# A change to a kernel

A Trainium2 kernel in raw Bass. Each change is traced through the code before it is run; then its result is given, and at the end why.

## The inputs

From the reference program:

~~~python
kernel_name = 'mk_conv_seq_d2_conv_nchw512_367a32'
~~~

The reference program's inputs, by name, type and shape:

~~~text
x: float32 [8, 512, 32, 32]
L0_conv_gn1_scale: float32 [512]
L0_conv_gn1_bias: float32 [512]
L0_conv_w_qkv: float32 [1536, 512]
L0_conv_b_qkv: float32 [1536]
L0_conv_w_proj: float32 [512, 512]
L0_conv_b_proj: float32 [512]
L0_conv_gn2_scale: float32 [512]
L0_conv_gn2_bias: float32 [512]
L1_conv_v_qkv: float32 [1536, 512]
L1_conv_g_qkv: float32 [1536]
L1_conv_v_out: float32 [512, 512]
L1_conv_g_out: float32 [512]
~~~

## The kernel

This version passes the check below. Parts that the changes do not touch are left out, as marked.

~~~python
import concourse.bass as bass
from concourse import mybir
from contextlib import ExitStack
B, C, N = 8, 512, 1024
HEADS = 8
CH = C // HEADS
P = 128
KB = C // P
NT = N // P
HALF = 512
PAIRS = HEADS // 2
UNITS0 = HEADS * 2
UNITS = UNITS0 + 2
STEPS0 = 4 * UNITS0
GN_EPS = 1e-5
RMS_EPS = 1e-4
RES = 2.0 ** -0.5
f32 = mybir.dt.float32
f32r = mybir.dt.float32r
# ... lines 20 to 44 stand in the diff
    ctx = ExitStack()
    with ctx:
# ... lines 47 to 50 left out
        def sem(name):
            return ctx.enter_context(nc.semaphore(name))
        d_wv = nc.dram_tensor("d_wv", [P, 4096], f32)
        d_wp = nc.dram_tensor("d_wp", [P, 4096], f32)
        d_qk = nc.dram_tensor("d_qk", [PAIRS, P, 2048], f32)
# ... lines 56 to 58 left out
        X = sb("X", [P, KB, N])
        XA = sb("XA", [P, KB, N])
        HH = sb("HH", [P, KB, N], f32r)
        HL = sb("HL", [P, KB, N], f32r)
        VT = sb("VT", [P, NT, N], f32r)
        ST = sb("ST", [P, 10, N], f32r)
        PB = sb("PB", [P, 8, N])
        PT = sb("PT", [P, 4, 2, HALF], f32r)
        W = [sb("W0", [P, 4096], f32r), sb("W1", [P, 4096], f32r)]
# ... lines 68 to 70 left out
        ones = sb("ones", [P, P])
# ... lines 72 to 74 left out
        mv = small[:, 48:56].rearrange("p (k s) -> p k s", k=KB)
        gmean, dev, wvar = small[:, 56:60], small[:, 60:64], small[:, 64:68]
        veps, rstd, coefA = small[:, 68:72], small[:, 72:76], small[:, 76:80]
        coefT, coefB = small[:, 80:84], small[:, 84:88]
# ... lines 79 to 83 left out
        bq, bk, bv = vec[:, 0:4], vec[:, 4:8], vec[:, 8:12]
        gs1, gb1, gs2, gb2, bp = (vec[:, 12 + 4 * i:16 + 4 * i] for i in range(5))
        g_l1 = vec[:, 32:48]
# ... lines 87 to 97 stand in the diff
            return ST[:, 6 + 2 * kind + part, :]
        w_full = [w[:, :].rearrange("p (h k n) -> p h k n", h=2, k=KB) for w in W]
        def w_qk(pair):
            w = W[1 if pair < 2 else 0][:, 2048 * (pair % 2):2048 * (pair % 2) + 2048]
            return w.rearrange("p (h k n) -> p h k n", h=2, k=KB)
# ... lines 103 to 118 left out
        s_dve_step = sem("dve_step")
        s_expo_set = sem("s_expo_set")
        s_const_set = sem("const_set")
        s_x_next = sem("x_next")
# ... lines 123 to 128 left out
        s_stack_a = sem("stack_a")
        s_stack_b = sem("stack_b")
        s_out_done = sem("out_done")
        s_big_full = sem("big_full")
        s_big_hi = sem("big_hi")
        s_v_ready = sem("v_ready")
        s_nat_ready = sem("nat_ready")
# ... lines 136 to 140 left out
        s_exp_done = sem("exp_done")
# ... lines 142 to 144 left out
        s_a_done = sem("a_done")
        s_a_hi = sem("a_hi")
        s_a_lo = sem("a_lo")
        s_a_lo_last = sem("s_a_lo_last")
        s_pr_ready = sem("pr_ready")
        s_gn_mean = sem("gn_mean")
# ... lines 151 to 161 stand in the diff
        s_r_ready = sem("r_ready")
        s_y_ready = sem("y_ready")
# ... lines 164 to 170 left out
        ld_qk = [sem(f"ld_qk{i}") for i in range(PAIRS)]
# ... lines 172 to 181 left out
        def product_parts(i):
            k = i % KB
            if i // KB == 0:
                return [(slice(0, HALF), 1.0)]
# ... lines 186 to 193 stand in the diff
            eng.sem_inc(s_waited, 1)
        def src_x(b):
            return x[b].rearrange("(k p) n -> p k n", p=P)
        @block.sync
        def _(sp):
# ... lines 199 to 213 left out
            for i in range(2):
                sp.dma_start(XA[:, i, :], wqk_t[2 + i]).then_inc(s_in_l0, 16)
            sp.wait_ge(s_split_lo, 6)
            sp.dma_start(d_wv[:], W[0][:].bitcast(f32)).then_inc(s_stored_l0, 16)
            sp.dma_start(d_wp[:], W[1][:].bitcast(f32)).then_inc(s_stored_l0, 16)
# ... lines 219 to 221 left out
            sp.dma_start(XA[:], src_x(0)).then_inc(s_x_next, 16)
            for i, dst in enumerate((d_u, d_m, d_g)):
                sp.wait_ge(s_prod_lo, KB * (i + 1))
                sp.dma_start(dst[:], product_stage(i).bitcast(f32)).then_inc(s_stored_l1, 16)
# ... lines 226 to 235 stand in the diff
                    own_wait(sp)
                moves = [("q", 64 * head, 0, 0), ("q", 64 - 64 * head, 0, 1)]
                moves += [("kh", q, 1, 0) for q in (0, 64)] + [("kl", q, 1, 1) for q in (0, 64)]
                for kind, to, what, part in moves:
                    sp.dma_start(stack(kind, head)[to:to + 64, :].bitcast(f32),
                                 unstacked(what, part)[rows, :].bitcast(f32))\
                      .then_inc(s_stack, 16)
# ... lines 243 to 256 stand in the diff
                stack_head(b, 1, 0)
                sp.dma_start(W[1][:].bitcast(f32), d_wp[:]).then_inc(s_ld_wp, 16)
# ... lines 259 to 262 left out
                sp.dma_start(W[0][:].bitcast(f32), d_g[:]).then_inc(s_ld_g, 16)
                stack_head(b, 3, 1)
                sp.wait_ge(s_big_full, big_count(b, ("proj", KB - 1)))
# ... lines 266 to 279 stand in the diff
                for j in range(8):
                    sp.wait_ge(s_y_out, b * 8 + j + 1 + CREDIT)
                    own_wait(sp)
                    c, e = j // 4, j % 4
                    sp.dma_start(out[b].rearrange("(k p) n -> p k n", p=P)[:, e, HALF * c:HALF * c + HALF],
                                 X[:, e, HALF * c:HALF * c + HALF]).then_inc(s_out_done, 16)
# ... lines 286 to 288 left out
        def _(pe):
            mm = nc.tensor.matmul
            def split_product(dst, stat, mov, ks):
                n, i = 3 * len(ks), 0
                for k in ks:
                    for sp_, mp_ in ((0, 0), (0, 1), (1, 0)):
                        last = mm(dst, stat(sp_, k), mov(mp_, k), start=(i == 0), stop=(i == n - 1))
                        i += 1
                return last
            def group_means(n, tile, operand, ready):
                pe.wait_ge(ready, n)
                mm(tile[:, 0:KB], gavg[:], operand, start=True, stop=True).then_inc(s_big_full, 1)
# ... lines 301 to 317 left out
            for i in range(KB):
# ... lines 319 to 322 left out
                last.then_inc(s_big_full, 1)
            pe.wait_ge(s_in_vec, 48)
            pe.wait_ge(s_prod_lo, SETUP_BIG - 1)
            group_means(1, big[0], mv[:, :, 0], s_gn_mean)
            pe.wait_ge(s_prod_lo, SETUP_BIG)
            group_means(1, big[1], wvar, s_gn_var)
# ... lines 329 to 338 stand in the diff
                        pe.wait_ge(reader, b * per + k + (2 if kind in ("gna", "gnb") else 1))
                    else:
                        pe.wait_ge(s_gn_veps, 2 * b + 1)
# ... lines 342 to 361 stand in the diff
                        pe.wait_ge(s_p_norm, b * 72 + 4 * u + 4)
                    if n >= 2:
                        pe.wait_ge(s_pt_ready, b * 144 + n - 1)
                    for t in range(4):
                        last = nc.tensor.transpose(tps[n % 2][:, P * t:P * t + P],
                                                   PB[:, 4 * (u % 2) + t, P * s:P * s + P], ident[:])
                    last.then_inc(s_t_full, 1)
                def values0(n):
# ... lines 370 to 376 stand in the diff
                        else:
                            pe.wait_ge(s_a_done, b * 16 + u - 1)
                    pe.wait_ge(s_pt_ready, b * 144 + n + 1)
                    for part in range(2):
# ... lines 381 to 384 left out
                def scores0(u, tb):
                    head = u // 2 % 2
                    if tb == 0 and u % 2 == 0:
                        pe.wait_ge((s_stack_a, s_stack_b)[head], (b * PAIRS + u // 4 + 1) * 96)
                    t = released(("s", 4 * u + tb))
                    tok = P * (4 * (u % 2) + tb)
                    for half in range(2):
                        cols = slice(HALF * half, HALF * half + HALF)
                        for i, kind in enumerate(("kh", "kl")):
                            last = mm(t[:, cols], stack("q", head)[:, tok:tok + P], stack(kind, head)[:, cols],
# ... lines 395 to 413 stand in the diff
                    if n > 0:
                        values0(n - 2)
                        values0(n - 1)
# ... lines 417 to 426 stand in the diff
                                last = mm(t[:, cols], w_full[1][:, wp, k, P * o:P * o + P], (HH, HL)[ap][:, k, cols],
                                          start=(k == 0 and i == 0), stop=(k == PAIRS - 1 and i == 2))
                    return last
# ... lines 430 to 437 stand in the diff
                    project_out(released(("proj", o)), o, range(PAIRS)).then_inc(s_big_full, 1)
                group_means(2 * b + 2, released(("gna", 0)), mv[:, :, 0], s_gn_mean)
                group_means(2 * b + 2, released(("gnb", 0)), wvar, s_gn_var)
# ... lines 441 to 446 stand in the diff
                    last.then_inc(s_big_full, 1)
                def project_vp(s):
                    t = released(("u", s))
                    split_product(t[:, 0:HALF], lambda h, k: (HH, HL)[h][:, k, P * s:P * s + P],
# ... lines 451 to 467 stand in the diff
                pe.wait_ge(s_ld_u, b * 16 + 16)
                for s in range(3):
                    project_vp(s)
                t = released(("r", 0))
                pe.wait_ge(s_diag_ready, b + 1)
                for half in range(2):
                    cols = slice(HALF * half, HALF * half + HALF)
                    last = mm(t[:, cols], ones[:], PB[:, 0, cols], start=True, stop=True)
                last.then_inc(s_big_full, 1)
                for s in range(3, NT):
                    project_vp(s)
                def scores1(i):
                    t = released(("s1", i))
                    for half in range(2):
                        cols = slice(HALF * half, HALF * half + HALF)
# ... lines 483 to 505 left out
                for c in range(2):
# ... lines 507 to 525 stand in the diff
            each_batch(pe, body)
        @block.scalar
        def _(act):
            act_fn = nc.scalar.activation
# ... lines 530 to 542 left out
            def product_hi(i):
# ... lines 544 to 546 left out
                for cols, factor in product_parts(i):
                    at = HALF * (i % KB)
# ... lines 549 to 556 left out
            act.wait_ge(s_q_scaled, PAIRS)
# ... lines 558 to 562 left out
            def norm_hi(n):
                for k in range(KB):
                    act.wait_ge(s_hn_f, n * 4 + k + 1)
                    act_fn(HH[:, k, :], XA[:, k, :], ACT.Copy).then_inc(s_hn_hi, 1)
# ... lines 567 to 586 stand in the diff
                    act.wait_ge(s_row_max, b * 64 + 4 * u + tb + 1)
                    i = 4 * (u % 2) + tb
                    act_fn(PB[:, i, :], t[:], ACT.Exp, bias=negmax[:, i:i + 1], accum_out=rowsum[:, i:i + 1])\
                        .then_inc(s_exp_done, 1)
                def pt_hi(u, s):
                    n = 8 * u + s
                    act.wait_ge(s_t_full, b * 144 + n + 1)
                    act_fn(pt_slot(u, s)[:, 0, :], tps[n % 2][:], ACT.Copy).then_inc(s_pt_hi, 1)
                def corr(u):
                    act.wait_ge(s_o_full, b * 24 + u + 1 + CREDIT)
                    if u:
# ... lines 598 to 616 stand in the diff
                    if tb == 2 and u >= 2:
# ... lines 618 to 638 stand in the diff
                    act_fn(ST[:, k, :], t[:], ACT.Copy).then_inc(s_big_hi, 1)
                act.wait_ge(s_diag_ready, b + 1)
                for s in range(NT):
                    t = full(("u", s))
                    act_fn(VT[:, s, 0:HALF], t[:, 0:HALF], ACT.Copy, scale=rcol[:, s:s + 1])\
                        .then_inc(s_big_hi, 1)
                def exps1(i):
                    act.wait_ge(s_neg_ready, b * 8 + i + 1)
                    act_fn(PB[:, i, :], PB[:, i, :], ACT.Exp, bias=negmax[:, i:i + 1], scale=rcol[:, i:i + 1],
                           accum_out=rowsum[:, i:i + 1]).then_inc(s_exp_done, 1)
                for i in range(4):
                    exps1(i)
                for c in range(2):
                    for tb in range(4):
                        pt_hi(UNITS0 + c, 2 * tb)
# ... lines 654 to 661 stand in the diff
            nc.gpsimd.memset(expo[:, 0:8], 0.5)
# ... lines 663 to 671 left out
            def group_rstd(n):
                pool.wait_ge(s_gn_veps, n)
                nc.gpsimd.tensor_tensor(rstd, veps, expo[:, 8:12], ALU.pow).then_inc(s_gn_rstd, 1)
            group_rstd(1)
            def body(b, last_batch):
                def normalise(n):
                    i = n % 8
                    pool.wait_ge(s_recip_done, b * 72 + n + 1)
# ... lines 680 to 712 stand in the diff
            V = nc.vector
            links = [0, 0]
            def link(instruction):
                instruction.then_inc(s_dve_step, 1)
                links[1] += 1
                dve.wait_ge(s_dve_step, links[0] + links[1])
            dve.sem_inc(s_y_out, CREDIT)
            dve.wait_ge(s_in_vec, 48)
            for n, rows in ((1, range(8, 12)), (2, range(0, 8))):
                dve.wait_ge(s_norm_pow, n)
                cols = slice(rows.start, rows.stop)
# ... lines 724 to 728 left out
            def product_lo(i):
                dve.wait_ge(s_prod_hi, i + 1)
                for cols, factor in product_parts(i):
                    at = HALF * (i % KB)
# ... lines 733 to 752 left out
            for i in range(PAIRS):
                dve.wait_ge(s_split_hi, i + 3)
                V.tensor_tensor(VT[:, 2 * i + 1, :], XA[:, (2, 3, 0, 1)[i], :], VT[:, 2 * i, :].bitcast(f32),
                                ALU.subtract).then_inc(s_split_lo, 1)
            for i in range(KB, 2 * KB):
                product_lo(i)
            def channel_stats(k):
                V.bn_stats(stats[:, k, 0:6], XA[:, k, 0:HALF])
                link(V.bn_stats(stats[:, k, 6:12], XA[:, k, HALF:N]))
                own_wait(dve)
                return V.bn_aggr(mv[:, k, :], stats[:, k, :])
            def group_var(tile, full_at):
                dve.wait_ge(s_big_full, full_at)
                link(V.tensor_copy(gmean, tile[:, 0:KB]))
# ... lines 767 to 785 stand in the diff
                     .then_inc(s_hn_ready, 1)
            dve.wait_ge(s_x_next, 16)
            for k in range(KB):
                last = channel_stats(k)
            last.then_inc(s_gn_mean, 1)
            for i in range(2 * KB, SETUP_BIG):
# ... lines 792 to 815 stand in the diff
                    dve.wait_ge(s_big_full, at(("s", 4 * u + tb)))
                    V.tensor_reduce(negmax[:, i:i + 1], tile(("s", 4 * u + tb))[:], axis=AX.X, op=ALU.max,
                                    negate=True).then_inc(s_row_max, 1)
                def recip(u, tb):
                    i = 4 * (u % 2) + tb
                    dve.wait_ge(s_exp_done, b * 72 + 4 * u + tb + 1)
                    V.reciprocal(rinv[:, i:i + 1], rowsum[:, i:i + 1]).then_inc(s_recip_done, 1)
                def pt_lo(u, s):
                    n = 8 * u + s
                    dve.wait_ge(s_pt_hi, b * 144 + n + 1)
                    V.tensor_tensor(pt_slot(u, s)[:, 1, :], tps[n % 2][:], pt_slot(u, s)[:, 0, :].bitcast(f32),
                                    ALU.subtract).then_inc(s_pt_ready, 1)
                def head_out(u):
                    dve.wait_ge(s_corr_done, b * 16 + u + 1)
                    r = slice(64 * (u // 2 % 2), 64 * (u // 2 % 2) + 64)
                    pair, c = u // 4, u % 2
# ... lines 832 to 880 stand in the diff
                     .then_inc(s_y_ready, 1)
                def vp_lo(s):
                    dve.wait_ge(s_big_hi, hi_count(b, ("u", s)))
# ... lines 884 to 888 left out
                dve.wait_ge(s_big_full, at(("sum", 0)))
# ... lines 890 to 910 left out
                    V.tensor_tensor_reduce(out=PB[:, i, :], in0=tile(("s1", i))[:], in1=RB[:], scale=1.0,
                                           scalar=NEG, op0=ALU.mult, op1=ALU.max,
                                           accum_out=rowmax1[:, i:i + 1]).then_inc(s_s1_ready, 1)
                def recip1(i):
                    dve.wait_ge(s_exp_done, b * 72 + 64 + i + 1)
                    V.reciprocal(rinv[:, i:i + 1], rowsum[:, i:i + 1]).then_inc(s_recip_done, 1)
                def layer_out(j):
                    c, e = j // 4, j % 4
                    dve.wait_ge(s_o_full, b * 24 + UNITS0 + j + 1 + CREDIT)
                    xs = X[:, e, HALF * c:HALF * c + HALF]
                    V.scalar_tensor_tensor(xs, ops[j % 2][:], wscale[:, 12 + e:13 + e], xs, ALU.mult, ALU.add)\
                     .then_inc(s_y_out, 1)
                for i in range(4):
# ... lines 924 to 964 stand in the diff
def kernel(**inputs):
# ... lines 966 to 998 left out
~~~

## The check

Each version is built for the chip and then run in the instruction-level simulator with its race detector on. The run must end, and the outputs must be finite and agree with the reference within bounds. A version can fail by a data race, a semaphore race, a deadlock, NaN or inf, wrong values, a read of memory that it has not written, or a refusal by the build. The simulator fills memory that was never written with NaN and refuses most reads of bytes that still belong to an earlier tile.

## Change 1, to the kernel above

~~~diff
--- before.py
+++ after.py
@@ -20,25 +20,33 @@
 ACT = mybir.ActivationFunctionType
 ALU = mybir.AluOpType
 AX = mybir.AxisListType
-BIG = [("v", 0), ("v", 1), ("qk", 0), ("qk", 1), ("v", 2), ("v", 3), ("v", 4)]
+QK_STEPS = (5, 7, 9, 11)
+def qk_part(step):
+    if step % 16 in QK_STEPS and step < STEPS0 - 16:
+        return 4 * (step // 16 + 1) + QK_STEPS.index(step % 16)
+    return None
+def a_parts(step):
+    return [divmod(i, 2) for i, at in enumerate(A_STEPS) if at == step]
+A_STEPS = (47, 49, 51, 53, 57, 60)
+BIG = [("v", 0)] + [("qk", j) for j in range(4)] + [("v", 1), ("v", 2), ("v", 3)]
 for _step in range(STEPS0):
-    if _step % 16 in (4, 8) and _step < STEPS0 - 16:
-        BIG.append(("qk", 2 * (_step // 16 + 1) + (_step % 16 - 4) // 4))
+    if qk_part(_step) is not None:
+        BIG.append(("qk", qk_part(_step)))
     BIG.append(("s", _step))
-    if _step < 3:
-        BIG.append(("v", 5 + _step))
 BIG += [("proj", k) for k in range(KB)] + [("gna", 0), ("gnb", 0)] + [("g", k) for k in range(KB)]
 BIG += [("y", 0), ("y", 1), ("sum", 0), ("y", 2), ("y", 3), ("u", 0), ("u", 1), ("u", 2), ("r", 0)]
-BIG += [("u", s) for s in range(3, NT)] + [("s1", t) for t in range(8)] + [("gna", 1), ("gnb", 1)]
+BIG += [("u", s) for s in range(3, NT)] + [("s1", t) for t in range(5)]
+BIG += [("gna", 1), ("s1", 5), ("gnb", 1), ("s1", 6), ("s1", 7)]
 NBIG = len(BIG)
 assert NBIG % 2 == 0
 HI = [key for key in BIG if key[0] in ("v", "qk", "y", "u")]
-BIG_AT = {name: i for i, name in enumerate(BIG)}
+BIG_LAST = [key for key in BIG if key not in (("gna", 1), ("gnb", 1))]
 SETUP_BIG = 3 * KB
 BIG_BASE = SETUP_BIG + 2
-DVE_LINKS = 23
+DVE_LINKS = 24
 SCALE0 = float(CH) ** -0.5
 SCALE1 = float(C) ** -0.5
+XC_PARTS = [(0, slice(0, HALF)), (0, slice(HALF, N))] + [(k, slice(0, N)) for k in range(1, KB)]
 LAG = 5
 CREDIT = 1
 def build(nc, x, wv_t, wp_t, wqk_t, v_qkv, v_out, wo_t, vecs, consts, out):
@@ -87,11 +95,15 @@
         big = [ps("big0", N), ps("big1", N)]
         tps = [ps("tps0", HALF), ps("tps1", HALF)]
         ops = [ps("ops0", HALF), ps("ops1", HALF)]
-        PT1 = W[1][:, :].rearrange("p (s h n) -> p s h n", s=4, h=2)
+        PT1 = W[1][:, 2048:4096].rearrange("p (s h n) -> p s h n", s=2, h=2)
         def pt_slot(u, s):
             if u < UNITS0:
                 return PT[:, s % 4, :, :]
-            return PT[:, s, :, :] if s < 4 else PT1[:, s - 4, :, :]
+            if s < 4:
+                return PT[:, s, :, :]
+            return ST[:, s + 4, :].rearrange("p (h n) -> p h n", h=2) if s < 6 else PT1[:, s - 6, :, :]
+        def v_heads(i):
+            return VT[:, 2 * i:2 * i + 2, :].rearrange("p t n -> p (t n)").rearrange("p (q x d) -> p q x d", x=4, d=CH)
         def stack(kind, head):
             return ST[:, {"q": 0, "kh": 2, "kl": 4}[kind] + head, :]
         def unstacked(kind, part):
@@ -151,11 +163,13 @@
         s_gn_var = sem("gn_var")
         s_gn_veps = sem("gn_veps")
         s_gn_rstd = sem("gn_rstd")
+        s_coef_b = sem("coef_b")
         s_res_sum = sem("res_sum")
         s_xc_ready = sem("xc_ready")
         s_xc_hi = sem("xc_hi")
         s_xc_lo = sem("xc_lo")
         s_prod_ready = sem("prod_ready")
+        s_prod_sum = sem("prod_sum")
         s_ms_done = sem("ms_done")
         s_rms_done = sem("rms_done")
         s_diag_ready = sem("diag_ready")
@@ -186,8 +200,10 @@
             if i // KB == 1:
                 return [(slice(0, HALF), SCALE1)]
             return [(slice(P * k, P * k + P), 1.0)] + ([(slice(P * k + P, HALF), 2.0)] if k < KB - 1 else [])
+        def big_at(b, key):
+            return (BIG_LAST if isinstance(b, int) else BIG).index(key)
         def big_count(b, key):
-            return BIG_BASE + b * NBIG + BIG_AT[key] + 1
+            return BIG_BASE + b * NBIG + big_at(b, key) + 1
         def hi_count(b, key):
             return b * len(HI) + HI.index(key) + 1
         def own_wait(eng):
@@ -226,10 +242,11 @@
             sp.wait_ge(s_stored_l0, 96)
             sp.wait_ge(s_stored_l1, 48)
             sp.dma_start(W[0][:].bitcast(f32), d_wv[:]).then_inc(s_ld_wv, 16)
+            sp.dma_start(w_qk(0).rearrange("p h k n -> p (h k n)").bitcast(f32), d_qk[0]).then_inc(ld_qk[0], 16)
             def stack_head(b, pair, head):
                 rows = slice(64 * head, 64 * head + 64)
                 s_stack = (s_stack_a, s_stack_b)[head]
-                sp.wait_ge(s_nat_ready, b * 8 + 2 * pair + 2)
+                sp.wait_ge(s_nat_ready, b * 16 + 4 * pair + 4)
                 own_wait(sp)
                 if pair:
                     sp.wait_ge(s_big_full, big_count(b, ("s", 16 * (pair - 1) + 8 * head + 7)))
@@ -243,14 +260,13 @@
             def body(b, last):
                 sp.wait_ge(s_o_full, b * 24 + CREDIT)
                 own_wait(sp)
-                for i in (0, 1):
-                    sp.dma_start(w_qk(i).rearrange("p h k n -> p (h k n)").bitcast(f32), d_qk[i]).then_inc(ld_qk[i], 16)
+                sp.dma_start(w_qk(1).rearrange("p h k n -> p (h k n)").bitcast(f32), d_qk[1]).then_inc(ld_qk[1], 16)
                 stack_head(b, 0, 0)
                 stack_head(b, 0, 1)
                 sp.wait_ge(s_out_done, (b * 8 + CREDIT) * 16)
                 own_wait(sp)
                 sp.dma_start(X[:], src_x(b)).then_inc(s_x_res, 16)
-                sp.wait_ge(s_big_full, big_count(b, ("v", NT - 1)))
+                sp.wait_ge(s_big_full, big_count(b, ("v", NT // 2 - 1)))
                 own_wait(sp)
                 for i in (2, 3):
                     sp.dma_start(w_qk(i).rearrange("p h k n -> p (h k n)").bitcast(f32), d_qk[i]).then_inc(ld_qk[i], 16)
@@ -266,14 +282,18 @@
                 own_wait(sp)
                 sp.dma_start(W[1][:].bitcast(f32), d_m[:]).then_inc(s_ld_m, 16)
                 if not last:
-                    sp.wait_ge(s_xc_ready, b * KB + KB)
-                    sp.wait_ge(s_xc_hi, b * KB + KB)
+                    sp.wait_ge(s_xc_ready, (b + 1) * len(XC_PARTS))
+                    sp.wait_ge(s_xc_hi, (b + 1) * len(XC_PARTS))
                     own_wait(sp)
                     sp.dma_start(XA[:], src_x(b + 1)).then_inc(s_x_next, 16)
                 sp.wait_ge(s_big_full, big_count(b, ("g", KB - 1)))
                 own_wait(sp)
                 sp.dma_start(W[0][:].bitcast(f32), d_u[:]).then_inc(s_ld_u, 16)
                 if not last:
+                    sp.wait_ge(s_big_full, big_count(b, ("y", KB - 1)))
+                    own_wait(sp)
+                    sp.dma_start(w_qk(0).rearrange("p h k n -> p (h k n)").bitcast(f32), d_qk[0])\
+                      .then_inc(ld_qk[0], 16)
                     sp.wait_ge(s_big_full, big_count(b, ("u", NT - 1)))
                     own_wait(sp)
                     sp.dma_start(W[0][:].bitcast(f32), d_wv[:]).then_inc(s_ld_wv, 16)
@@ -329,10 +349,10 @@
             pe.wait_ge(s_const_set, 1)
             def body(b, last_batch):
                 def released(key):
-                    i = BIG_AT[key]
+                    i = big_at(b, key)
                     if i >= 2:
-                        kind, k = BIG[i - 2]
-                        reader, per = {"v": (s_v_ready, 8), "qk": (s_nat_ready, 8), "s": (s_exp_done, 72),
+                        kind, k = (BIG_LAST if last_batch else BIG)[i - 2]
+                        reader, per = {"v": (s_v_ready, 4), "qk": (s_nat_ready, 16), "s": (s_exp_done, 72),
                                        "proj": (s_pr_ready, 4), "gna": (s_gn_var, 2), "gnb": (s_gn_veps, 2),
                                        "g": (s_prod_ready, 4), "sum": (s_ms_done, 1), "r": (s_r_ready, 1),
                                        "y": (s_y_ready, 4), "u": (s_vp_ready, 8), "s1": (s_s1_ready, 8)}[kind]
@@ -342,20 +362,21 @@
                     return big[i % 2]
                 pe.wait_ge(s_hn_ready, b * KB + KB)
                 pe.wait_ge(s_ld_wv, b * 16 + 16)
-                def project_v(s):
-                    t = released(("v", s))
-                    split_product(t[:, 0:HALF], lambda h, k: (HH, HL)[h][:, k, P * s:P * s + P],
-                                  lambda h, k: w_full[0][:, h, k, :], range(KB)).then_inc(s_big_full, 1)
+                def project_v(i):
+                    t = released(("v", i))
+                    for s in (2 * i, 2 * i + 1):
+                        last = split_product(t[:, HALF * (s % 2):HALF * (s % 2) + HALF],
+                                             lambda h, k: (HH, HL)[h][:, k, P * s:P * s + P],
+                                             lambda h, k: w_full[0][:, h, k, :], range(KB))
+                    last.then_inc(s_big_full, 1)
                 def project_qk(j):
-                    pair, what = j // 2, j % 2
-                    if what == 0:
+                    pair, what, half = j // 4, j % 4 // 2, j % 2
+                    if j % 4 == 0:
                         pe.wait_ge(ld_qk[pair], b * 16 + 16)
                     t = released(("qk", j))
-                    for half in range(2):
-                        cols = slice(HALF * half, HALF * half + HALF)
-                        last = split_product(t[:, cols], lambda h, k: w_qk(pair)[:, h, k, P * what:P * what + P],
-                                             lambda h, k: (HH, HL)[h][:, k, cols], range(KB))
-                    last.then_inc(s_big_full, 1)
+                    cols = slice(HALF * half, HALF * half + HALF)
+                    split_product(t[:, 0:HALF], lambda h, k: w_qk(pair)[:, h, k, P * what:P * what + P],
+                                  lambda h, k: (HH, HL)[h][:, k, cols], range(KB)).then_inc(s_big_full, 1)
                 def transposes(u, s):
                     n = 8 * u + s
                     if s == 0:
@@ -370,7 +391,7 @@
                     u, s = n // 8, n % 8
                     if s == 0:
                         if u == 0:
-                            pe.wait_ge(s_v_ready, b * 8 + 8)
+                            pe.wait_ge(s_v_ready, b * 4 + 4)
                             pe.wait_ge(s_y_out, b * 8 + CREDIT)
                         elif u == 1:
                             pe.wait_ge(s_y_out, b * 8 + CREDIT)
@@ -395,19 +416,16 @@
                                       start=(i == 0), stop=(i == 1))
                     last.then_inc(s_big_full, 1)
                 project_v(0)
-                project_v(1)
-                project_qk(0)
-                project_qk(1)
-                for s in (2, 3, 4):
-                    project_v(s)
+                for j in range(4):
+                    project_qk(j)
+                for i in (1, 2, 3):
+                    project_v(i)
                 for step in range(STEPS0 + LAG):
                     u, tb, n = step // 4, step % 4, 2 * (step - LAG)
-                    if step % 16 in (4, 8) and step < STEPS0 - 16:
-                        project_qk(2 * (step // 16 + 1) + (step % 16 - 4) // 4)
+                    if qk_part(step) is not None:
+                        project_qk(qk_part(step))
                     if step < STEPS0:
                         scores0(u, tb)
-                    if step < 3:
-                        project_v(5 + step)
                     if n >= 0:
                         transposes(n // 8, n % 8)
                         transposes(n // 8, n % 8 + 1)
@@ -417,10 +435,13 @@
                 values0(8 * UNITS0 - 2)
                 values0(8 * UNITS0 - 1)
                 pe.wait_ge(s_ld_wp, b * 16 + 16)
-                pe.wait_ge(s_a_hi, b * 4 + 3)
-                pe.wait_ge(s_a_lo, b * 3 + 3)
+                pe.wait_ge(s_a_hi, b * 8 + 6)
+                pe.wait_ge(s_a_lo, b * 6 + 6)
                 def project_out(t, o, pairs):
                     for half in range(2):
+                        if o == 0 and pairs == [PAIRS - 1]:
+                            pe.wait_ge(s_a_hi, b * 8 + 7 + half)
+                            pe.wait_ge(s_a_lo_last, b * 2 + 1 + half)
                         cols = slice(HALF * half, HALF * half + HALF)
                         for k in pairs:
                             for i, (wp, ap) in enumerate(((0, 0), (0, 1), (1, 0))):
@@ -430,8 +451,6 @@
                 tiles = [released(("proj", o)) for o in range(2)]
                 for o in range(2):
                     project_out(tiles[o], o, range(PAIRS - 1))
-                pe.wait_ge(s_a_hi, b * 4 + 4)
-                pe.wait_ge(s_a_lo_last, b + 1)
                 for o in range(2):
                     project_out(tiles[o], o, [PAIRS - 1]).then_inc(s_big_full, 1)
                 for o in (2, 3):
@@ -441,6 +460,10 @@
                 def from_x1(kind, k, slot, blocks=range(KB)):
                     t = released((kind, k))
                     for half in range(2):
+                        if kind == "g" and (k or half):
+                            pe.wait_ge(s_xc_lo, b * len(XC_PARTS) + k + 2)
+                        elif kind == "g":
+                            pe.wait_ge(s_xc_lo, b * len(XC_PARTS) + 1)
                         cols = slice(HALF * half, HALF * half + HALF)
                         last = split_product(t[:, cols], lambda h, j: w_full[slot][:, h, j, P * k:P * k + P],
                                              lambda h, j: (HH, HL)[h][:, j, cols], blocks)
@@ -451,17 +474,14 @@
                                   lambda h, k: w_full[0][:, h, k, :], range(KB)).then_inc(s_big_full, 1)
                 pe.wait_ge(s_ld_g, b * 16 + 16)
                 for k in range(KB):
-                    pe.wait_ge(s_xc_lo, b * 4 + k + 1)
                     from_x1("g", k, 0, range(k + 1))
                 pe.wait_ge(s_ld_m, b * 16 + 16)
                 from_x1("y", 0, 1)
                 from_x1("y", 1, 1)
                 t = released(("sum", 0))
-                pe.wait_ge(s_prod_ready, b * 4 + 4)
+                pe.wait_ge(s_prod_sum, b + 1)
                 for s in range(NT):
-                    for k in range(KB):
-                        last = mm(t[:, s:s + 1], PB[:, 4 + k, P * s:P * s + P], ones[:, 0:1],
-                                  start=(k == 0), stop=(k == KB - 1))
+                    last = mm(t[:, s:s + 1], PB[:, 4, P * s:P * s + P], ones[:, 0:1], start=True, stop=True)
                 last.then_inc(s_big_full, 1)
                 from_x1("y", 2, 1)
                 from_x1("y", 3, 1)
@@ -507,19 +527,19 @@
                     for tb in range(4):
                         if c == 0:
                             scores1(4 + tb)
+                            if tb == 0 and not last_batch:
+                                group_means(2 * b + 3, released(("gna", 1)), mv[:, :, 0], s_gn_mean)
+                            if tb == 1 and not last_batch:
+                                group_means(2 * b + 3, released(("gnb", 1)), wvar, s_gn_var)
                         transposes(UNITS0 + c, 2 * tb)
                         transposes(UNITS0 + c, 2 * tb + 1)
                         if tb:
                             for s in (2 * tb - 2, 2 * tb - 1):
                                 values1(c, 0, s)
                                 values1(c, 1, s)
-                    if c == 0 and not last_batch:
-                        group_means(2 * b + 3, released(("gna", 1)), mv[:, :, 0], s_gn_mean)
                     for s in (6, 7):
                         values1(c, 0, s)
                         values1(c, 1, s)
-                    if c == 1 and not last_batch:
-                        group_means(2 * b + 3, released(("gnb", 1)), wvar, s_gn_var)
                     for e in (2, 3):
                         for s in range(8):
                             values1(c, e, s)
@@ -567,20 +587,20 @@
             norm_hi(0)
             def body(b, last_batch):
                 def full(key):
-                    i = BIG_AT[key]
-                    act.wait_ge(s_big_full, BIG_BASE + b * NBIG + i + 1)
-                    return big[i % 2]
-                def v_hi(s):
-                    t = full(("v", s))
-                    act_fn(VT[:, s, :].rearrange("p (q x d) -> p q x d", q=PAIRS, x=4)[:, :, 0:4:3, :],
-                           t[:, 0:HALF].rearrange("p (q x d) -> p q x d", q=PAIRS, x=2), ACT.Copy)\
+                    act.wait_ge(s_big_full, big_count(b, key))
+                    return big[big_at(b, key) % 2]
+                def v_hi(i):
+                    t = full(("v", i))
+                    act_fn(v_heads(i)[:, :, 0:4:3, :], t[:, :].rearrange("p (q x d) -> p q x d", x=2, d=CH), ACT.Copy)\
                         .then_inc(s_big_hi, 1)
                 def qk_hi(j):
                     t = full(("qk", j))
-                    if j >= 2:
-                        act.wait_ge(s_stack_a, (b * PAIRS + j // 2) * 96)
-                        act.wait_ge(s_stack_b, (b * PAIRS + j // 2) * 96)
-                    act_fn(unstacked(j % 2, 0), t[:], ACT.Identity, bias=(bq, bk)[j % 2][:, j // 2:j // 2 + 1])\
+                    pair, what, half = j // 4, j % 4 // 2, j % 2
+                    if pair:
+                        act.wait_ge(s_stack_a, (b * PAIRS + pair) * 96)
+                        act.wait_ge(s_stack_b, (b * PAIRS + pair) * 96)
+                    act_fn(unstacked(what, 0)[:, HALF * half:HALF * half + HALF], t[:, 0:HALF], ACT.Identity,
+                           bias=(bq, bk)[what][:, pair:pair + 1])\
                         .then_inc(s_big_hi, 1)
                 def exps(u, tb):
                     t = full(("s", 4 * u + tb))
@@ -598,19 +618,19 @@
                         act.wait_ge(s_a_done, b * 16 + u)
                     lo, to = ((64, 0), (0, 64))[u // 2 % 2]
                     act_fn(RB[to:to + 64, 0:HALF], ops[u % 2][lo:lo + 64, :], ACT.Copy).then_inc(s_corr_done, 1)
-                def a_hi(pair):
-                    act.wait_ge(s_a_done, b * 16 + 4 * pair + 4)
-                    act_fn(HH[:, pair, :], XA[:, pair, :], ACT.Copy).then_inc(s_a_hi, 1)
+                def a_hi(pair, half):
+                    act.wait_ge(s_a_done, b * 16 + 4 * pair + half + 3)
+                    cols = slice(HALF * half, HALF * half + HALF)
+                    act_fn(HH[:, pair, cols], XA[:, pair, cols], ACT.Copy).then_inc(s_a_hi, 1)
                 v_hi(0)
-                v_hi(1)
-                qk_hi(0)
-                qk_hi(1)
-                for s in (2, 3, 4):
-                    v_hi(s)
+                for j in range(4):
+                    qk_hi(j)
+                for i in (1, 2, 3):
+                    v_hi(i)
                 for step in range(STEPS0 + LAG):
                     u, tb, n = step // 4, step % 4, 2 * (step - LAG)
-                    if step % 16 in (4, 8) and step < STEPS0 - 16:
-                        qk_hi(2 * (step // 16 + 1) + (step % 16 - 4) // 4)
+                    if qk_part(step) is not None:
+                        qk_hi(qk_part(step))
                     if n >= 0:
                         pt_hi(n // 8, n % 8)
                         pt_hi(n // 8, n % 8 + 1)
@@ -618,21 +638,22 @@
                         corr(u - 2)
                     if step < STEPS0:
                         exps(u, tb)
-                    if step < 3:
-                        v_hi(5 + step)
-                    if tb == 3 and 13 <= u < 16:
-                        a_hi(u - 13)
+                    for part in a_parts(step):
+                        a_hi(*part)
+                a_hi(3, 0)
                 corr(UNITS0 - 1)
-                a_hi(3)
+                a_hi(3, 1)
                 for o in range(KB):
                     t = full(("proj", o))
                     if o == 0:
-                        act.wait_ge(s_a_lo, b * 3 + 3)
-                        act.wait_ge(s_a_lo_last, b + 1)
+                        act.wait_ge(s_a_lo, b * 6 + 6)
+                        act.wait_ge(s_a_lo_last, b * 2 + 2)
                     act_fn(XA[:, o, :], t[:], ACT.Identity, bias=bp[:, o:o + 1]).then_inc(s_pr_ready, 1)
-                for k in range(KB):
-                    act.wait_ge(s_res_sum, b * 4 + k + 1)
-                    act_fn(HH[:, k, :], XA[:, k, :], ACT.Identity, bias=coefB[:, k:k + 1], scale=RES)\
+                for i, (k, cols) in enumerate(XC_PARTS):
+                    act.wait_ge(s_res_sum, b * len(XC_PARTS) + i + 1)
+                    if i == 0:
+                        act.wait_ge(s_coef_b, b + 1)
+                    act_fn(HH[:, k, cols], XA[:, k, cols], ACT.Identity, bias=coefB[:, k:k + 1], scale=RES)\
                         .then_inc(s_xc_hi, 1)
                 for k in range(KB):
                     t = full(("y", k))
@@ -654,8 +675,8 @@
                         pt_hi(UNITS0 + c, 2 * tb + 1)
                         if c == 0:
                             exps1(4 + tb)
-                if not last_batch:
-                    norm_hi(b + 1)
+                    if c == 0 and not last_batch:
+                        norm_hi(b + 1)
             each_batch(act, body)
         @block.gpsimd
         def _(pool):
@@ -680,33 +701,36 @@
                     own_wait(pool)
                     nc.gpsimd.tensor_scalar(PB[:, i, :], PB[:, i, :], rinv[:, i:i + 1], 1.0, ALU.mult, ALU.mult)\
                       .then_inc(s_p_norm, 1)
-                def a_lo(pair):
-                    pool.wait_ge(s_a_hi, b * 4 + pair + 1)
-                    nc.gpsimd.tensor_tensor(HL[:, pair, :], XA[:, pair, :], HH[:, pair, :].bitcast(f32),
+                def a_lo(pair, half):
+                    pool.wait_ge(s_a_hi, b * 8 + 2 * pair + half + 1)
+                    cols = slice(HALF * half, HALF * half + HALF)
+                    nc.gpsimd.tensor_tensor(HL[:, pair, cols], XA[:, pair, cols], HH[:, pair, cols].bitcast(f32),
                                             ALU.subtract).then_inc(s_a_lo, 1)
                 for n in range(4 * UNITS0):
                     normalise(n)
-                    if n % 4 == 2 and n // 4 in (14, 15):
-                        a_lo(n // 4 - 14)
-                a_lo(2)
+                    for part in a_parts(n):
+                        a_lo(*part)
                 group_rstd(2 * b + 2)
-                for k in range(KB):
-                    pool.wait_ge(s_res_sum, b * 4 + k + 1)
+                pool.wait_ge(s_coef_b, b + 1)
+                for i, (k, cols) in enumerate(XC_PARTS):
+                    pool.wait_ge(s_res_sum, b * len(XC_PARTS) + i + 1)
                     own_wait(pool)
-                    nc.gpsimd.tensor_scalar(X[:, k, :], XA[:, k, :], RES, coefB[:, k:k + 1], ALU.mult, ALU.add)\
+                    nc.gpsimd.tensor_scalar(X[:, k, cols], XA[:, k, cols], RES, coefB[:, k:k + 1], ALU.mult, ALU.add)\
                       .then_inc(s_xc_ready, 1)
                 pool.wait_ge(s_ms_done, b + 1)
                 nc.gpsimd.tensor_tensor(rms, mean_sq, expo[:, 0:8], ALU.pow).then_inc(s_rms_done, 1)
                 for i in range(8):
+                    if i == 4:
+                        normalise(64 + 3)
+                        if not last_batch:
+                            group_rstd(2 * b + 3)
                     pool.wait_ge(s_s1_ready, b * 8 + i + 1)
                     own_wait(pool)
                     nc.gpsimd.tensor_scalar(negmax[:, i:i + 1], rowmax1[:, i:i + 1], rcol[:, i:i + 1], -1.0,
                                             ALU.mult, ALU.mult).then_inc(s_neg_ready, 1)
-                    if i:
+                    if i and i != 4:
                         normalise(64 + i - 1)
                 normalise(71)
-                if not last_batch:
-                    group_rstd(2 * b + 3)
             each_batch(pool, body)
         @block.vector
         def _(dve):
@@ -767,19 +791,18 @@
                 link(V.tensor_tensor(dev, mv[:, :, 0], gmean, ALU.subtract))
                 link(V.tensor_tensor(dev, dev, dev, ALU.mult))
                 V.tensor_tensor(wvar, dev, mv[:, :, 1], ALU.add).then_inc(s_gn_var, 1)
-            def group_coefs(n, tile, full_at, scale, bias, times):
+            def group_coefs(n, tile, full_at, scale, bias):
                 dve.wait_ge(s_big_full, full_at)
                 V.tensor_scalar(veps, tile[:, 0:KB], GN_EPS, None, ALU.add).then_inc(s_gn_veps, 1)
                 dve.wait_ge(s_gn_rstd, n)
                 link(V.tensor_tensor(coefA, rstd, scale, ALU.mult))
                 link(V.tensor_tensor(coefT, gmean, coefA, ALU.mult))
-                link(V.tensor_tensor(coefB, bias, coefT, ALU.subtract))
-                if times != 1.0:
-                    link(V.tensor_scalar(coefB, coefB, times, None, ALU.mult))
-            def norm_split(n):
+                return V.tensor_tensor(coefB, bias, coefT, ALU.subtract)
+            def norm_f32():
                 for k in range(KB):
                     V.tensor_scalar(XA[:, k, :], XA[:, k, :], coefA[:, k:k + 1], coefB[:, k:k + 1],
                                     ALU.mult, ALU.add).then_inc(s_hn_f, 1)
+            def norm_lo(n):
                 for k in range(KB):
                     dve.wait_ge(s_hn_hi, n * 4 + k + 1)
                     V.tensor_tensor(HL[:, k, :], XA[:, k, :], HH[:, k, :].bitcast(f32), ALU.subtract)\
@@ -792,24 +815,28 @@
                 product_lo(i)
             dve.wait_ge(s_gn_mean, 1)
             group_var(big[0], SETUP_BIG + 1)
-            group_coefs(1, big[1], SETUP_BIG + 2, gs1, gb1, 1.0)
-            norm_split(0)
+            link(group_coefs(1, big[1], SETUP_BIG + 2, gs1, gb1))
+            norm_f32()
+            norm_lo(0)
             links_before = links[1]
             def body(b, last_batch):
                 links[0], links[1] = links_before + b * DVE_LINKS, 0
                 def at(key):
                     return big_count(b, key)
                 def tile(key):
-                    return big[BIG_AT[key] % 2]
-                def v_lo(s):
-                    dve.wait_ge(s_big_hi, hi_count(b, ("v", s)))
-                    v = VT[:, s, :].rearrange("p (q x d) -> p q x d", q=PAIRS, x=4)
-                    V.tensor_tensor(v[:, :, 1:3, :], tile(("v", s))[:, 0:HALF].rearrange("p (q x d) -> p q x d", q=PAIRS, x=2),
+                    return big[big_at(b, key) % 2]
+                def v_lo(i):
+                    dve.wait_ge(s_big_hi, hi_count(b, ("v", i)))
+                    v = v_heads(i)
+                    V.tensor_tensor(v[:, :, 1:3, :], tile(("v", i))[:].rearrange("p (q x d) -> p q x d", x=2, d=CH),
                                     v[:, :, 0:4:3, :].bitcast(f32), ALU.subtract).then_inc(s_v_ready, 1)
                 def qk_lo(j):
+                    pair, what, half = j // 4, j % 4 // 2, j % 2
                     dve.wait_ge(s_big_hi, hi_count(b, ("qk", j)))
-                    V.scalar_tensor_tensor(unstacked(j % 2, 1), tile(("qk", j))[:], (bq, bk)[j % 2][:, j // 2:j // 2 + 1],
-                                           unstacked(j % 2, 0).bitcast(f32), ALU.add, ALU.subtract)\
+                    cols = slice(HALF * half, HALF * half + HALF)
+                    V.scalar_tensor_tensor(unstacked(what, 1)[:, cols], tile(("qk", j))[:, 0:HALF],
+                                           (bq, bk)[what][:, pair:pair + 1],
+                                           unstacked(what, 0)[:, cols].bitcast(f32), ALU.add, ALU.subtract)\
                      .then_inc(s_nat_ready, 1)
                 def row_max(u, tb):
                     i = 4 * (u % 2) + tb
@@ -832,49 +859,59 @@
                     V.scalar_tensor_tensor(XA[r, pair, HALF * c:HALF * c + HALF], ops[u % 2][r, :], bv[r, pair:pair + 1],
                                            RB[r, 0:HALF], ALU.add, ALU.add).then_inc(s_a_done, 1)
                 v_lo(0)
-                v_lo(1)
-                qk_lo(0)
-                qk_lo(1)
-                for s in (2, 3, 4):
-                    v_lo(s)
+                for j in range(4):
+                    qk_lo(j)
+                for i in (1, 2, 3):
+                    v_lo(i)
                 for step in range(STEPS0 + LAG):
                     u, tb, n = step // 4, step % 4, 2 * (step - LAG)
-                    if step % 16 in (4, 8) and step < STEPS0 - 16:
-                        qk_lo(2 * (step // 16 + 1) + (step % 16 - 4) // 4)
+                    if qk_part(step) is not None:
+                        qk_lo(qk_part(step))
                     if 1 <= step <= STEPS0:
                         recip((step - 1) // 4, (step - 1) % 4)
                     if step < STEPS0:
                         row_max(u, tb)
-                    if step < 3:
-                        v_lo(5 + step)
                     if n >= 0:
                         pt_lo(n // 8, n % 8)
                         pt_lo(n // 8, n % 8 + 1)
                     if tb == 2 and u >= 2:
                         head_out(u - 2)
-                head_out(UNITS0 - 1)
-                dve.wait_ge(s_a_hi, b * 4 + 4)
-                V.tensor_tensor(HL[:, 3, :], XA[:, 3, :], HH[:, 3, :].bitcast(f32), ALU.subtract)\
-                 .then_inc(s_a_lo_last, 1)
+                for half in range(2):
+                    if half:
+                        head_out(UNITS0 - 1)
+                    dve.wait_ge(s_a_hi, b * 8 + 7 + half)
+                    cols = slice(HALF * half, HALF * half + HALF)
+                    V.tensor_tensor(HL[:, 3, cols], XA[:, 3, cols], HH[:, 3, cols].bitcast(f32), ALU.subtract)\
+                     .then_inc(s_a_lo_last, 1)
                 for k in range(KB):
                     dve.wait_ge(s_pr_ready, b * 4 + k + 1)
                     last = channel_stats(k)
                 last.then_inc(s_gn_mean, 1)
                 dve.wait_ge(s_gn_mean, 2 * b + 2)
                 group_var(tile(("gna", 0)), at(("gna", 0)))
-                group_coefs(2 * b + 2, tile(("gnb", 0)), at(("gnb", 0)), gs2, gb2, RES)
+                link(group_coefs(2 * b + 2, tile(("gnb", 0)), at(("gnb", 0)), gs2, gb2))
+                V.tensor_scalar(coefB, coefB, RES, None, ALU.mult).then_inc(s_coef_b, 1)
                 dve.wait_ge(s_x_res, b * 16 + 16)
-                for k in range(KB):
-                    V.scalar_tensor_tensor(XA[:, k, :], XA[:, k, :], coefA[:, k:k + 1], X[:, k, :], ALU.mult, ALU.add)\
-                     .then_inc(s_res_sum, 1)
-                    if k >= 2:
-                        xc_lo(b, k - 2)
-                xc_lo(b, KB - 2)
-                xc_lo(b, KB - 1)
+                for i, (k, cols) in enumerate(XC_PARTS):
+                    V.scalar_tensor_tensor(XA[:, k, cols], XA[:, k, cols], coefA[:, k:k + 1], X[:, k, cols],
+                                           ALU.mult, ALU.add).then_inc(s_res_sum, 1)
+                    if i >= 2:
+                        xc_lo(b, i - 2)
+                xc_lo(b, len(XC_PARTS) - 2)
+                xc_lo(b, len(XC_PARTS) - 1)
                 for k in range(KB):
                     dve.wait_ge(s_big_full, at(("g", k)))
                     V.tensor_tensor(PB[:, 4 + k, :], tile(("g", k))[:], X[:, k, :], ALU.mult)\
                      .then_inc(s_prod_ready, 1)
+                    if k:
+                        dve.wait_ge(s_prod_ready, b * 4 + k + 1)
+                        if k > 1:
+                            dve.wait_ge(s_dve_step, links[0] + links[1])
+                        total = V.tensor_tensor(PB[:, 4, :], PB[:, 4, :], PB[:, 4 + k, :], ALU.add)
+                        if k < KB - 1:
+                            total.then_inc(s_dve_step, 1)
+                            links[1] += 1
+                total.then_inc(s_prod_sum, 1)
                 def y_lo(k):
                     dve.wait_ge(s_big_hi, hi_count(b, ("y", k)))
                     V.tensor_tensor(ST[:, 4 + k, :], tile(("y", k))[:], ST[:, k, :].bitcast(f32), ALU.subtract)\
@@ -924,41 +961,44 @@
                     scaled_max(i)
                     if i:
                         recip1(i - 1)
+                    if not last_batch:
+                        if i == 0:
+                            dve.wait_ge(s_x_next, (b + 2) * 16)
+                        last = channel_stats(i)
+                if not last_batch:
+                    last.then_inc(s_gn_mean, 1)
                 recip1(3)
                 for tb in range(4):
                     scaled_max(4 + tb)
-                    if not last_batch:
-                        if tb == 0:
-                            dve.wait_ge(s_x_next, (b + 2) * 16)
-                        last = channel_stats(tb)
-                        if tb == 3:
-                            last.then_inc(s_gn_mean, 1)
+                    if not last_batch and tb == 0:
+                        dve.wait_ge(s_gn_mean, 2 * b + 3)
+                        group_var(tile(("gna", 1)), at(("gna", 1)))
+                    if not last_batch and tb == 2:
+                        group_coefs(2 * b + 3, tile(("gnb", 1)), at(("gnb", 1)), gs1, gb1).then_inc(s_dve_step, 1)
+                        links[1] += 1
                     pt_lo(UNITS0, 2 * tb)
                     pt_lo(UNITS0, 2 * tb + 1)
                     recip1(4 + tb)
                 layer_out(0)
                 layer_out(1)
                 if not last_batch:
-                    dve.wait_ge(s_gn_mean, 2 * b + 3)
-                    group_var(tile(("gna", 1)), at(("gna", 1)))
+                    dve.wait_ge(s_dve_step, links[0] + links[1])
+                    norm_f32()
                 layer_out(2)
+                if not last_batch:
+                    norm_lo(b + 1)
                 layer_out(3)
                 for s in range(NT):
                     pt_lo(UNITS0 + 1, s)
-                if not last_batch:
-                    group_coefs(2 * b + 3, tile(("gnb", 1)), at(("gnb", 1)), gs1, gb1, 1.0)
-                layer_out(4)
-                layer_out(5)
-                if not last_batch:
-                    norm_split(b + 1)
-                layer_out(6)
-                layer_out(7)
+                for j in range(4, 8):
+                    layer_out(j)
                 if not last_batch:
                     assert links[1] == DVE_LINKS, links[1]
-            def xc_lo(b, k):
-                dve.wait_ge(s_xc_hi, b * 4 + k + 1)
-                dve.wait_ge(s_xc_ready, b * 4 + k + 1)
-                V.tensor_tensor(HL[:, k, :], X[:, k, :], HH[:, k, :].bitcast(f32), ALU.subtract)\
+            def xc_lo(b, i):
+                k, cols = XC_PARTS[i]
+                dve.wait_ge(s_xc_hi, b * len(XC_PARTS) + i + 1)
+                dve.wait_ge(s_xc_ready, b * len(XC_PARTS) + i + 1)
+                V.tensor_tensor(HL[:, k, cols], X[:, k, cols], HH[:, k, cols].bitcast(f32), ALU.subtract)\
                  .then_inc(s_xc_lo, 1)
             each_batch(dve, body)
 NEG = -3.0e38
~~~

### Trace

1. Hunks in order.
- Tables: `BIG` is reordered (v as 4 tiles, qk as 16), `BIG_LAST`, `A_STEPS`, `XC_PARTS` and `DVE_LINKS = 24` appear.
- `PT1` shrinks to `W[1][2048:]`; slots 4 and 5 move to ST[8], ST[9]; `v_heads` views VT.
- New semaphores `coef_b` and `prod_sum`; `big_at` replaces `BIG_AT`.
- SP: w_qk(0) is loaded early, and counts follow 16 nat_ready and 5 XC parts.
- PE: v tiles paired, qk tiles halved, waits in `project_out` and `from_x1`, one-row sum, gna1/gnb1 moved into the c == 0 loop.
- ACT: `v_hi`, `qk_hi`, `a_hi` halves, XC parts, `norm_hi` after c == 0.
- Pool: `a_lo` halves, XC parts, `group_rstd(2 * b + 3)` moved inside the `i` loop.
- DVE: `group_coefs` split, `norm_f32`/`norm_lo`, running product sum, early `channel_stats`, group work inside the `tb` loop.

2. Tables. The length of `BIG` is 8 + 64 + 12 + 4 + 2 + 4 + 9 + 5 + 5 + 5 = 118, even, so parity holds over batches. The tail is gna1 at 113, s1-5 at 114, gnb1 at 115, s1-6 at 116, s1-7 at 117. Does a new batch's tile 0 overwrite s1-6 while DVE reads it? For i < 2 the printed wait is `pe.wait_ge(s_gn_veps, 2 * b + 1)`. Before that, PE ran `transposes(17, 0)` behind `s_p_norm >= b*72 + 72`; that follows exp 71, neg_ready 8 and s1_ready 8. The chain orders the reuse.

3. Link count. The gs2 coefficients lose one link (4 to 3), because the RES multiply now increments `s_coef_b`. The gs1 coefficients keep three (two inside, one by hand). The sum adds `if k < KB - 1` for k = 1, 2, which is two. 23 - 1 + 2 = 24, equal to `DVE_LINKS`. The Trainium skill's Vector engine page says a same-engine read after write needs a semaphore; the adds wait on `s_prod_ready` and on `s_dve_step`, so they have one.

4. Memory moves. ST[8] and ST[9] hold k hi/lo in layer 0, while y takes ST[0..7], so the layer 1 slots are free. The next batch's `qk_hi` waits for a later PE tile. w_qk(0) occupies W[1][0:2048], PT1 the other half; the reload waits for ("y", 3), the last use of d_m. `ld_qk[0]` reaches 16(b+1), matching PE's wait. `v_heads` gives [128, 8, 2, 64] on both sides, 1024 elements per partition, and each half of a v tile is one PSUM bank.

5. Layer 0 schedule. qk 15 is at step 43, and `a_hi(0, 0)` writes HH at step 47, after ACT has waited for that tile. `a_hi(pair, half)` waits for a_done 4·pair + half + 3: 3 for (0,0), meaning heads 0 to 2, and 12 for (2,1) at step 60, produced at DVE step 54. At step 5 the order qk4, s5, transposes(0,0) needs exp 3, exp 4 and p_norm 4, all produced at earlier steps. Nothing cycles here.

6. XC parts and product. g with k = 0, half 0 needs xc_lo 1, half 1 needs 2, k = 1 needs 3: the parts match. `coefB` is guarded by `s_coef_b` on ACT and Pool. XA's refill waits for 5 xc_ready and 5 xc_hi per batch. PE's sum waits for `s_prod_sum`. These close.

7. Layer 1, batch b = 0, first half. DVE runs `scaled_max(0..3)` with `channel_stats(0..3)`, raising `s_gn_mean` to 3. Pool does neg 0 to 3 and `normalise(64)` to `normalise(66)`. At i = 4 Pool runs `normalise(67)`, so p_norm reaches 68 and PE's transposes(16, 0) may go. Then comes `group_rstd(2 * b + 3)`, whose first line is `pool.wait_ge(s_gn_veps, n)` with n = 3.

8. Who raises `s_gn_veps` to 3? Setup gives 1 and gnb0 gives 2. The third is inside `group_coefs(2 * b + 3, ...)`, which DVE calls under `if not last_batch and tb == 2`. What must DVE pass before tb == 2? At tb = 0 it runs `scaled_max(4)`, `group_var`, two `pt_lo`, then `recip1(4 + tb)`, so `recip1(4)` with `dve.wait_ge(s_exp_done, b * 72 + 64 + i + 1)`, that is 69.

9. Who gives exp_done 69? The first 64 come from `exps`, the next four from `exps1(0..3)`, and number 69 from `exps1(4)` on ACT. Its wait is `act.wait_ge(s_neg_ready, b * 8 + i + 1)`, that is 5. The only printed increment of `s_neg_ready` is the Pool `tensor_scalar` in the `i` loop, one per i. The fifth is at i = 4, and stands after `group_rstd(2 * b + 3)` in Pool's order.

10. Could an engine go around? Pool sits at `s_gn_veps >= 3` with neg_ready = 4. ACT sits in `exps1(4)` with exp_done = 68. DVE sits in `recip1(4)` at tb = 0, two trips short of `group_coefs`. A wait in an engine's own stream blocks what follows: the Trainium skill's architecture page says each engine has its own instruction stream and that they synchronize only through semaphores. The cycle Pool → DVE → ACT → Pool is closed and depends on no timing.

11. Does PE break it? PE can issue scores1(5) and gnb1 at tb = 1, since gna1's reader `group_var` runs at DVE tb = 0 before the stop. But veps is a DVE instruction, so a full gnb1 tile does not help. The last batch skips `group_rstd`, but batch 0 is not last.

12. Remaining places. `norm_f32` after `layer_out(1)` follows scores1(7) on PE, so printed uses of HH and HL would be clear of it; s1-7's release by `s_gn_veps` 2b+3 hangs on the same missing increment. The body of `scores1` and `each_batch` are left out, and the cycle does not rest on them.

13. Weighing. No race, uncovered read or illegal operand showed earlier in batch 0. The certain fault is the position of `group_rstd(2 * b + 3)` before Pool's neg 4, while the DVE instruction it waits for comes after `recip1(4)`. The forecast is that the first batch stops in layer 1 with ACT, Pool and DVE waiting on each other.

Verdict before the run: it deadlocks (chance of passing: 3 in 100).

### Result

The version deadlocked.

~~~text
DeadlockException: Deadlock detected!
simulate(): machine quiescent with 44 timeline(s) still parked — deadlock:
  core 0 I-10904: parked on SemWait { wait: SyncWait { sync_type: semaphore, id: 138, ant_name: Some("exp_done"), wait_mode: sem_ge_reg, wait_value: None, wait_reg: Some("DVE_tmp_10901") }, receive_overhead_ns: 7 }
  core 0 I-263: parked on SemWait { wait: SyncWait { sync_type: semaphore, id: 169, ant_name: Some("y_out"), wait_mode: sem_ge_reg, wait_value: None, wait_reg: Some("SP_tmp_260") }, receive_overhead_ns: 0 }
  core 0 I-3349: parked on SemWait { wait: SyncWait { sync_type: semaphore, id: 164, ant_name: Some("s1_ready"), wait_mode: sem_ge_reg, wait_value: None, wait_reg: Some("PE_tmp_2702") }, receive_overhead_ns: 29 }
~~~

## Trying a fix

Steps 7 to 10 found this fault. The `DVE_tmp` wait on `exp_done` is `recip1(4)`; the `PE_tmp` wait on `s1_ready` is likely `scores1(6)` behind it. The `group_coefs` call needs `recip1(5)` first, hence Pool's sixth `s_neg_ready`; `group_rstd` therefore belongs at i == 6.

~~~diff
--- before.py
+++ after.py
@@ -723,6 +723,6 @@
                     if i == 4:
                         normalise(64 + 3)
-                        if not last_batch:
-                            group_rstd(2 * b + 3)
+                    if i == 6 and not last_batch:
+                        group_rstd(2 * b + 3)
                     pool.wait_ge(s_s1_ready, b * 8 + i + 1)
                     own_wait(pool)
~~~

Pool now issues neg 4 and neg 5 before it waits for `s_gn_veps`. ACT can finish `exps1(5)`, DVE can pass `recip1(5)` and `scaled_max(6)`, and `group_coefs` supplies the count. `scores1(7)` then finds its tile released. No count or space changes. The remaining risk is a race or a wait in the later batch overlap, which this deadlock hid; the order traced there looks sound. Chance of passing: 80 in 100.

The patched version passed the check.

The run confirms that moving `group_rstd` to `i == 6` removes the deadlock and that no second fault shows; the patched version was not run on a chip. The patch cures the fault. The call still stands inside the `i` loop, before `normalise(71)`, and the rest of the change stays. A call after the `s_neg_ready` increment at `i == 5` or `i == 6` would break the cycle too, by the same order of waits (not run).

## Why change 1 failed

The rule comes from the code: a wait in an engine's stream must not precede an increment that the wait itself depends on. Before the change Pool called `group_rstd(2 * b + 3)` after `normalise(71)`, so every increment of its `i` loop had been issued by then, and no wait of DVE on the way to `group_coefs` could need a later one from that loop.

A chip would hang too: the skill's hang page lists unsatisfiable semaphore waits as a cause, and no timing enters this cycle.

The trace in hindsight. The forecast was right. Steps 7 to 10 decided it, above all step 9: the fifth neg_ready "stands after `group_rstd(2 * b + 3)` in Pool's order". Recounted: BIG 118, links 23 - 1 + 2 = 24, p_norm 68, veps 2, exp_done 68, neg_ready 4; all agree. Step 11 left PE's resting place open. Step 5 is wrong in one phrase: an `a_done` count of 3 means the units `head_out(0)` to `head_out(2)`, each one half of a head's columns, and not heads 0 to 2; the wait it gives is right. Step 12 settles only the printed uses of HH and HL, since part of the body of `scores1` is left out. Steps 2 to 6 concern places that the patch does not touch; the patched version keeps them all and passed, which supports their closings for the inputs of this check.

To carry over. When a wait is moved earlier in one engine's loop, follow the instruction that satisfies it back through the other engines' streams, and check that none of its predecessors needs an increment that the moved wait now precedes.
